# A change to a kernel

A Trainium2 kernel in raw Bass. Each change is traced through the code before it is run; then its result is given, and at the end why.

## The inputs

The reference program's inputs, by name, type and shape:

~~~text
dense_ctx: float32 [2048, 16]
ids: int32 [2048, 16]
tbl_0: float32 [1000, 256]
tbl_1: float32 [1000, 256]
tbl_2: float32 [1250, 256]
tbl_3: float32 [12500, 256]
tbl_4: float32 [1000, 256]
tbl_5: float32 [1250, 256]
tbl_6: float32 [1250, 256]
tbl_7: float32 [1000, 256]
tbl_8: float32 [1000, 256]
tbl_9: float32 [12500, 256]
tbl_10: float32 [1000, 256]
tbl_11: float32 [1000, 256]
tbl_12: float32 [12500, 256]
tbl_13: float32 [12500, 256]
tbl_14: float32 [12500, 256]
tbl_15: float32 [1000, 256]
W_top1: float32 [64, 512]
b_top1: float32 [512]
W_top2: float32 [512, 256]
b_top2: float32 [256]
W_top3: float32 [256, 1]
L0_rec_Ws: float32 [3, 16, 256]
L0_rec_bs: float32 [3, 16]
~~~

## The kernel

This version passes the check below. Lines that stand in the diff are not repeated here, as marked.

~~~python
# ... lines 1 to 7 stand in the diff
NB = B // P
NC = E // P
FB = 4
NK = F // FB
COLS = F * P
BANK = FB * P
PIECE = FB * BANK
ROWS = 2 * O
FF = F * F
LAST = NB - 1
STEPS = NB + 1
PAIRS = [(f, g, c) for f, g in ((0, 1), (0, 2), (1, 2), (0, 3), (1, 3), (2, 3)) for c in range(NC)]
NP = len(PAIRS)
# ... lines 21 to 33 stand in the diff
    return NK * NC * t + NC * block_order(t).index(k) + c + 1
def pair(t, f, g, c):
# ... lines 36 to 41 stand in the diff
    for n, (first, tiles) in enumerate(CHUNKS):
# ... lines 43 to 60 stand in the diff
    ctx = ExitStack()
    with ctx:
        def sb(name, shape, dt=f32):
            return ctx.enter_context(nc.sbuf_tensor(name, shape, dt))
        def sem(name):
            return ctx.enter_context(nc.semaphore(name))
        gathered = sb("gathered", [P, 2, F, E])
        xt = sb("xt", [P, 2, NC, COLS])
        squares = sb("squares", [P, NC, COLS])
        prods = sb("prods", [P, RING, PIECE])
        inner = sb("inner", [P, NC, NK, 2, 3 * P])
        relus = sb("relus", [P, RELUS, BANK])
        u_all = sb("u_all", [P, BANK])
# ... lines 74 to 91 stand in the diff
        bt2 = sb("bt2", [P, 2])
        h1 = sb("h1", [P, 4, WIDE])
# ... lines 94 to 100 stand in the diff
        top_loaded = sem("top_loaded")
        rows_loaded = [[sem(f"rows_loaded{r}{k}") for k in range(NK)] for r in range(2)]
        bias_ready = sem("bias_ready")
        sum_cleared = sem("sum_cleared")
        block_done = sem("block_done")
        xt_ready = sem("xt_ready")
        pair_ready = sem("pair_ready")
        pair_done = sem("pair_done")
        first_inner_ready = sem("first_inner_ready")
        inner_ready = sem("inner_ready")
        inner_done = sem("inner_done")
        squares_ready = sem("squares_ready")
        squares_done = sem("squares_done")
        clip_ready = sem("clip_ready")
        added = sem("added")
        zs_ready = sem("zs_ready")
        u_done = sem("u_done")
        u_ready = sem("u_ready")
        u_here = [sem(f"u_here{r}") for r in range(2)]
        u_next = [sem(f"u_next{r}") for r in range(2)]
# ... lines 121 to 127 stand in the diff
        top_done = sem("top_done")
# ... lines 129 to 141 stand in the diff
            return ap.rearrange("p (f b) -> p f b", f=FB).unsqueeze(2).to_broadcast([P, FB, FB, P])
        def over_f(ap):
            return ap.rearrange("p (g b) -> p g b", g=FB).unsqueeze(1).to_broadcast([P, FB, FB, P])
        def piece(ap):
            return ap.rearrange("p (f g b) -> p f g b", f=FB, g=FB)
        def inner_product(engine, t, d, k0):
            x = xt[:, t % 2, :, :].rearrange("p c (k n) -> p c k n", k=NK)[:, :, k0:, :]
            n = P * (FB - d)
            into = inner[:, :, k0:, min(d, 2) - 1, :]
            into = into[:, :, :, 2 * P:3 * P] if d == 3 else into[:, :, :, 0:n]
            return engine.tensor_tensor(into, x[:, :, :, 0:n], x[:, :, :, P * d:P * d + n], ALU.mult)
        @block.gpsimd
        def _(pool):
            pool.wait_ge(idx_loaded, 16)
            def gather(t):
                for k in block_order(t):
                    if t >= 2:
                        pool.wait_ge(block_done, turn(t - 2, k, NC - 1))
                    for f in range(FB * k, FB * (k + 1)):
                        pool.indirect_dma_start(
                            out=gathered[:, t % 2, f, :], out_offset=None, in_=tables[f],
                            in_offset=bass.IndirectOffsetOnAxis(ap=idx[:, F * t + f:F * t + f + 1].bitcast(u32),
                                                                axis=0),
                        ).then_inc(rows_loaded[t % 2][k], 16)
            def inner_products(t):
                pool.wait_ge(xt_ready, NK * NC * (t + 1))
                pool.wait_ge(inner_done, t)
                for d in range(1, FB):
                    inner_product(nc.gpsimd, t, d, 0).then_inc(inner_ready, 1)
            for t in range(3):
                gather(t)
            for t in range(1, NB):
                inner_products(t)
                if t + 2 < NB:
                    gather(t + 2)
        @block.sync
        def _(sp):
# ... lines 179 to 199 stand in the diff
                sp.dma_start(out[first:first + tiles, :].rearrange("a p -> (a p)").unsqueeze(0),
# ... lines 201 to 218 stand in the diff
        def _(dve):
            nc.vector.memset(ps_sum[:, 0:P], 0.0).then_inc(sum_cleared, 1)
            nc.vector.memset(ztop[:, LAST, :], 0.0).then_inc(cleared, 1)
            nc.vector.memset(u_sb[:, 0, :], 0.0).then_inc(cleared, 1)
            dve.wait_ge(consts_loaded, 16 * NCONST)
            nc.vector.tensor_tensor(bias0x2[:], bias0_sb[:], bias0_sb[:], ALU.add).then_inc(bias_ready, 1)
            def product(t, n):
                f, g, c = PAIRS[n]
                dve.wait_ge(xt_ready, max(turn(t, f, c), turn(t, g, c)))
                if NP * t + n >= RING:
                    dve.wait_ge(pair_done, NP * t + n - RING + 1)
                nc.vector.tensor_tensor(piece(prods[:, (NP * t + n) % RING, :]), over_f(x_bank(g, c)[:, :]),
                                        over_g(columns(t, f, c)), ALU.mult).then_inc(pair_ready, 1)
# ... lines 232 to 260 stand in the diff
            act.wait_ge(bias_ready, 1)
            def evacuate(t, k, c):
                act.wait_ge(block_done, turn(t, k, c))
                if t >= 2 and k == 0 and c == 0:
                    act.wait_ge(pair_ready, NP * (t - 1))
                    act.wait_ge(inner_ready, (FB - 1) * (t - 2))
                if t >= 1 and k == 0 and c == 0:
                    act.wait_ge(u_done, t)
                nc.scalar.activation(columns(t, k, c), x_bank(k, c)[:, :], ACT.Copy).then_inc(xt_ready, 1)
            def square(t):
# ... lines 271 to 276 stand in the diff
                if group == "squares":
                    act.wait_ge(squares_done, t + 1)
                elif group == "inner":
                    act.wait_ge(inner_done, t + 1)
                else:
                    act.wait_ge(pair_done, NP * t + 4 * ("ABC".index(group) + 1))
                if n >= RELUS:
                    act.wait_ge(added, n - RELUS + 1)
                width = {"squares": 2 * P, "inner": 3 * P}.get(group, BANK)
                bank = ps_misc if group in ("squares", "inner") else ps_pairs
                once = group == "squares"
                nc.scalar.activation(relus[:, n % RELUS, 0:width], bank[:, 0:width], ACT.Relu,
                                     bias=(bias0_sb if once else bias0x2)[:, 0:1],
                                     scale=1.0 if once else 2.0).then_inc(clip_ready, 1)
            def keep_sums(s):
# ... lines 292 to 312 stand in the diff
                if j < 4:
                    done = nc.scalar.activation(h1[:, j, 0:width], bank[:, 0:width], ACT.Relu, bias=bt1[:, j:j + 1])
                elif j < 6:
                    done = nc.scalar.activation(h2[:, j - 4, 0:width], bank[:, 0:width], ACT.Relu,
                                                bias=bt2[:, j - 4:j - 3])
                else:
                    if n:
                        act.wait_ge(stored, 16 * n)
                    done = nc.scalar.activation(y[0:1, 0:width], bank[0:1, 0:width], ACT.Copy)
                done.then_inc(top_ready, 1)
# ... lines 323 to 378 stand in the diff
        @block.tensor
        def _(pe):
            pe.wait_ge(ident_loaded, 16)
            def transposes(t, k, c):
                r = t % 2
                pe.wait_ge(rows_loaded[r][k], 16 * FB * (t // 2 + 1))
                if k == 2:
                    pe.wait_ge(xt_ready, turn(t, 0, c))
                elif k == 3:
                    pe.wait_ge(pair_ready, pair(t, 0, 1, c))
                elif t:
                    pe.wait_ge(pair_ready, pair(t - 1, k + 1, k + 2, c))
                for i in range(FB):
                    last = nc.tensor.transpose(x_bank(k, c)[:, P * i:P * (i + 1)],
                                               gathered[:, r, FB * k + i, P * c:P * (c + 1)], ident[:])
                last.then_inc(block_done, 1)
            def misc_free(t, what):
                if what == "u":
                    if t:
                        pe.wait_ge(clip_ready, clipped(t - 1, "inner"))
                elif what == "squares":
                    pe.wait_ge(u_ready, t + 1)
                else:
                    pe.wait_ge(clip_ready, clipped(t, "squares"))
            def contract(t, n):
                part, group = n // 2 % 2, n // 4
                c = n % NC
                pe.wait_ge(pair_ready, NP * t + n + 1)
                if n % 4 == 0 and (t or group):
                    pe.wait_ge(clip_ready, clipped(t, "ABC"[group - 1]) if group else clipped(t - 1, "C"))
                for q in range(FB):
                    last = nc.tensor.matmul(ps_pairs[ROWS * q:ROWS * (q + 1), :], w0_sb[:, part, c, :],
                                            prods[:, (NP * t + n) % RING, BANK * q:BANK * (q + 1)],
                                            start=(part == c == 0), stop=(part == 1 and c == NC - 1))
                last.then_inc(pair_done, 1)
            def contract_squares(t):
                misc_free(t, "squares")
                for c in range(NC):
                    pe.wait_ge(squares_ready, NC * t + c + 1)
                    for part in range(2):
                        for q in range(FB):
                            f = FB * q + 2 * part
                            last = nc.tensor.matmul(ps_misc[ROWS * q:ROWS * (q + 1), 0:2 * P], w0_sb[:, part, c, :],
                                                    squares[:, c, P * f:P * (f + 2)],
                                                    start=(part == c == 0), stop=(part == 1 and c == NC - 1))
                last.then_inc(squares_done, 1)
            def contract_inner(t):
                misc_free(t, "inner")
                if top_jobs(t):
                    n, j, _ = top_jobs(t)[-1]
                    pe.wait_ge(top_ready, NJOBS * n + j + 1)
                if t:
                    pe.wait_ge(inner_ready, (FB - 1) * t)
                else:
                    pe.wait_ge(first_inner_ready, FB - 1)
                for part in range(2):
                    for c in range(NC):
                        for q in range(FB):
                            last = nc.tensor.matmul(ps_misc[ROWS * q:ROWS * (q + 1), 0:3 * P], w0_sb[:, part, c, :],
                                                    inner[:, c, q, part, :],
                                                    start=(part == c == 0), stop=(part == 1 and c == NC - 1))
                last.then_inc(inner_done, 1)
            def add_sums(t, group):
# ... lines 442 to 482 stand in the diff
                for c in range(NC):
                    for j in range(NK):
                        last = nc.tensor.matmul(ps_misc[ROWS * j:ROWS * (j + 1), :], wu_sb[:, c, :],
                                                columns(s, j, c), start=(c == 0), stop=(c == NC - 1))
                last.then_inc(u_done, 1)
            def top(n, j, part=None):
# ... lines 489 to 512 stand in the diff
                into = bank[:, 0:width] if j < 6 else bank[0:ROWS, 0:width]
                for c in range(count) if part is None else [part]:
                    pe.wait_ge(top_ready, NJOBS * n + (c + 1 if j < 6 else 5 + c))
                    m = weights[:, c, P * (j - 4):P * (j - 3)] if j < 6 else weights[:, c, :]
                    done = nc.tensor.matmul(into, m, h[:, c, 0:width], start=(c == 0), stop=(c == count - 1))
                    if c == count - 1:
                        done.then_inc(top_done, 1)
            def top_slot(t, slot):
                jobs = top_jobs(t)
                if len(jobs) == 4:
                    top(*jobs[slot][:2])
                elif jobs:
                    n, j, count = jobs[0]
                    if slot < count:
                        top(n, j, slot)
            for k in range(3):
                for c in range(NC):
# ... lines 530 to 605 stand in the diff
    import numpy as np
    import concourse.bacc as bacc
    from concourse import mybir as mb
    from concourse.bass_utils import run_bass_kernel_spmd
    f4 = np.float32
    get = lambda n: np.asarray(inputs[n])
    Ws, bs = get("L0_rec_Ws"), get("L0_rec_bs")
    wt = Ws.reshape(L, O, NC, P).transpose(3, 2, 0, 1)
    o = np.arange(O)
    w0 = np.zeros((P, 2, NC, ROWS), f4)
    w0[:, 0, :, :O] = w0[:, 1, :, O:] = wt[:, :, 0]
# ... lines 617 to 634 stand in the diff
        "ids": np.ascontiguousarray(get("ids").reshape(NB, P, F).transpose(1, 0, 2)).reshape(P, NB * F),
        "dense": np.ascontiguousarray(get("dense_ctx").T).reshape(DENSE, NB, P),
# ... lines 637 to 648 stand in the diff
        "b_top2": np.ascontiguousarray(get("b_top2").reshape(2, P).T),
    }
    nc = bacc.Bacc("TRN2", target_bir_lowering=False, num_devices=1)
    aps = [nc.dram_tensor(f"in_{n}", a.shape, mb.dt.from_np(a.dtype), kind="ExternalInput").ap()
           for n, a in arrays.items()]
    out = nc.dram_tensor("out_y", (NB, P), mb.dt.float32, kind="ExternalOutput").ap()
    tower(nc, aps[:F], *aps[F:], out)
    r = run_bass_kernel_spmd(nc, [{f"in_{n}": a for n, a in arrays.items()}], core_ids=[0])
    return np.asarray(r.results[0]["out_y"]).reshape(B, 1)
~~~

## The check

Each version is built for the chip and then run in the instruction-level simulator with its race detector on. The run must end, and the outputs must be finite and agree with the reference within bounds. A version can fail by a data race, a semaphore race, a deadlock, NaN or inf, wrong values, a read of memory that it has not written, or a refusal by the build. The simulator fills memory that was never written with NaN and refuses most reads of bytes that still belong to an earlier tile.

## Change 1, to the kernel above

~~~diff
--- before.py
+++ after.py
@@ -1,7 +1,6 @@
 import concourse.bass as bass
 from concourse import mybir
 from contextlib import ExitStack
-from itertools import chain
 B, F, E, L, O = 2048, 16, 256, 3, 16
 DENSE, H1, H2 = 16, 512, 256
 P = 128
@@ -21,13 +20,16 @@
 RING = 4
 ZRING = 2
 NZ = NK
+LAYER_AFTER = (4, 5, 7, 8)
 GROUPS = ["A", "squares", "B", "inner", "C"]
 NG = len(GROUPS)
 RELUS = 2
-CHUNKS = [(0, 4), (4, 4), (8, 4), (12, 2), (14, 1), (15, 1)]
+LAST_STEP = NB
+CHUNKS = [(0, 4), (4, 4), (8, 4), (12, 2), (14, 2)]
 NCHUNK = len(CHUNKS)
 NJOBS = 7
 WIDE = 4 * P
+TOP_ROWS = L * O + DENSE
 def block_order(t):
     return (0, 1, 2, 3) if t == 0 else (0, 2, 1, 3)
 def turn(t, k, c):
@@ -36,6 +38,8 @@
     return NP * t + PAIRS.index((f, g, c)) + 1
 def clipped(t, group):
     return NG * t + GROUPS.index(group) + 1
+def layer_pieces(s):
+    return NZ // 2 if s == LAST_STEP else NZ
 def top_jobs(t):
     size = [1] * 4 + [4] * 2 + [2]
     jobs = []
@@ -43,18 +47,13 @@
         start = first + tiles + 2
         if tiles == 4:
             jobs += [(n, j, size[j]) for j in range(NJOBS) if t == min(NB, start + max(0, j - 3))]
-        elif t == start and t < STEPS + 1:
-            jobs += [(n, j, size[j]) for j in range(NJOBS)]
     return jobs
 def moves(s):
-    z0 = [(0, O, s)] if s < NB else []
-    z1 = [(ROWS * q + O, O, s - 1) for q in range(1, FB)] if 1 <= s <= NB else []
-    z2 = [(ROWS * q, O, s - 2) for q in range(1, FB)] if 2 <= s <= NB else []
-    return z0 + z1 + z2
+    return [(layer, s - layer) for layer in range(L) if 0 <= s - layer < NB]
 def moved(s):
     return 16 * sum(len(moves(i)) for i in range(s + 1))
-def tower(nc, tables, ids, dense, w0, wu, bias0, bias12, identity, pick0, pick12, select, w_top1, w_top2, w_top3,
-          b_top1, b_top2, out):
+def tower(nc, tables, ids, dense, w0, wu, bias0, bias12, identity, pick0, pick12, join, w_top1, w_z2, w_top2,
+          w_top3, b_top1, b_top2, out):
     f32, i32, u32 = mybir.dt.float32, mybir.dt.int32, mybir.dt.uint32
     ALU = mybir.AluOpType
     ACT = mybir.ActivationFunctionType
@@ -74,18 +73,21 @@
         u_sb = sb("u_sb", [P, 2, BANK])
         zprods = sb("zprods", [P, ZRING, PIECE])
         zs = sb("zs", [P, 2, P])
-        ztop = sb("ztop", [P, NB, P])
+        zc = sb("zc", [TOP_ROWS, 2, P])
+        zb = sb("zb", [P, F * P])
+        ztop = sb("ztop", [TOP_ROWS, NB, P])
         idx = sb("idx", [P, NB * F], i32)
         w0_sb = sb("w0_sb", [P, 2, NC, ROWS])
         wu_sb = sb("wu_sb", [P, NC, ROWS])
         bias0_sb = sb("bias0_sb", [P, 1])
         bias0x2 = sb("bias0x2", [P, 1])
-        bias12_sb = sb("bias12_sb", [P, 1])
+        bias12_sb = sb("bias12_sb", [P, 2])
         ident = sb("ident", [P, P])
         pick0_sb = sb("pick0_sb", [P, ROWS])
-        pick12_sb = sb("pick12_sb", [P, ROWS])
-        select_sb = sb("select_sb", [P, F, P])
-        wt1 = sb("wt1", [P, 2, H1])
+        pick12_sb = sb("pick12_sb", [P, 2, ROWS])
+        join_sb = sb("join_sb", [P, TOP_ROWS])
+        wt1 = sb("wt1", [TOP_ROWS, H1])
+        wz2 = sb("wz2", [P, H1])
         wt2 = sb("wt2", [P, 4, H2])
         wt3 = sb("wt3", [P, 2, ROWS])
         bt1 = sb("bt1", [P, 4])
@@ -94,7 +96,8 @@
         h2 = sb("h2", [P, 2, WIDE])
         y = sb("y", [1, WIDE])
         ps = [ctx.enter_context(nc.psum_tensor(f"ps{i}", [P, BANK], f32)) for i in range(8)]
-        ps_x, ps_pairs, ps_misc, ps_z, ps_sum = ps[0:4], ps[4], ps[5], ps[6], ps[7]
+        ps_x, ps_pairs, ps_misc, ps_u, ps_sum = ps[0:4], ps[4], ps[5], ps[6], ps[7]
+        z_dram = [nc.dram_tensor(f"z_dram{r}", (ROWS, P), f32).ap() for r in range(2)]
         idx_loaded = sem("idx_loaded")
         ident_loaded = sem("ident_loaded")
         consts_loaded = sem("consts_loaded")
@@ -121,7 +124,11 @@
         cleared = sem("cleared")
         dense_loaded = sem("dense_loaded")
         z_moved = sem("z_moved")
-        z_done = sem("z_done")
+        z_joined = sem("z_joined")
+        zc_ready = sem("zc_ready")
+        z_written = sem("z_written")
+        zb_here = sem("zb_here")
+        step_u_ready = sem("step_u_ready")
         zprods_ready = sem("zprods_ready")
         zclip_ready = sem("zclip_ready")
         zadded = sem("zadded")
@@ -129,13 +136,13 @@
         top_ready = sem("top_ready")
         stored = sem("stored")
         block = ctx.enter_context(nc.Block())
-        NCONST, NTOP = 7, 5
+        NCONST, NTOP = 7, 6
         def x_bank(k, c):
             return ps_x[c if k % 2 == 0 else NC + c]
-        def z_bank(s, i):
-            return ps_z if i == 0 or s < NB - 1 else ps_x[i - 1]
         def top_bank(n, j):
-            return (ps_misc, ps_pairs, *ps_x, ps_z)[j] if n == NCHUNK - 1 else ps_misc
+            if n < NCHUNK - 2:
+                return ps_misc
+            return (ps_misc, ps_pairs, *ps_x, ps_pairs)[j]
         def columns(t, k, c):
             return xt[:, t % 2, c, BANK * k:BANK * (k + 1)]
         def over_g(ap):
@@ -179,21 +186,36 @@
             sp.dma_start(idx[:], ids).then_inc(idx_loaded, 16)
             sp.dma_start(ident[:], identity).then_inc(ident_loaded, 16)
             for dst, src in ((w0_sb[:], w0), (wu_sb[:], wu), (bias0_sb[:], bias0), (bias12_sb[:], bias12),
-                             (pick0_sb[:], pick0), (pick12_sb[:], pick12), (select_sb[:], select)):
+                             (pick0_sb[:], pick0), (pick12_sb[:], pick12), (join_sb[:], join)):
                 sp.dma_start(dst, src).then_inc(consts_loaded, 16)
             sp.wait_ge(cleared, 2)
-            sp.dma_start(ztop[O:ROWS, :, :], dense).then_inc(dense_loaded, 16)
-            for dst, src in ((wt1[:], w_top1), (wt2[:], w_top2), (wt3[:], w_top3), (bt1[:], b_top1),
+            sp.dma_start(ztop[L * O:TOP_ROWS, :, :], dense).then_inc(dense_loaded, 16)
+            for dst, src in ((wt1[:], w_top1), (wz2[:], w_z2), (wt2[:], w_top2), (wt3[:], w_top3), (bt1[:], b_top1),
                              (bt2[:], b_top2)):
                 sp.dma_start(dst, src).then_inc(top_loaded, 16)
-            def move_u(s, layer, into, landed):
+            def move_u(s, layer, half, into, landed):
                 for j in range(NK):
-                    rows = slice(ROWS * j + O * layer, ROWS * j + O * (layer + 1))
-                    sp.dma_start(u_sb[rows, into % 2, :], u_all[rows, :]).then_inc(landed, 16)
+                    rows, to = ROWS * j + O * layer, ROWS * j + O * half
+                    sp.dma_start(u_sb[to:to + O, into % 2, :], u_all[rows:rows + O, :]).then_inc(landed, 16)
+            def repeat_z(s):
+                sp.wait_ge(zc_ready, s + 1)
+                sp.dma_start(z_dram[s % 2], zc[0:ROWS, s % 2, :]).then_inc(z_written, 16)
+                sp.wait_ge(z_written, 16 * (s + 1))
+                if s:
+                    sp.wait_ge(zprods_ready, NZ * s)
+                for half in range(2):
+                    if s == LAST_STEP:
+                        z = z_dram[s % 2][O + O // 2 * half:O + O // 2 * (half + 1), :]
+                    else:
+                        z = z_dram[s % 2][O * half:O * (half + 1), :]
+                    z = z.rearrange("g b -> (g b)")
+                    for j in range(NK):
+                        to = ROWS * j + O * half
+                        sp.dma_start(zb[to:to + O, 0:z.shape[0]], z.partition_broadcast(O)).then_inc(zb_here, 16)
             def move_z(s):
-                sp.wait_ge(zs_ready, s + 1)
-                for row, rows, t in moves(s):
-                    sp.dma_start(ztop[row:row + rows, t, :], zs[row:row + rows, s % 2, :]).then_inc(z_moved, 16)
+                for layer, t in moves(s):
+                    rows = slice(O * layer, O * (layer + 1))
+                    sp.dma_start(ztop[rows, t, :], zc[rows, s % 2, :]).then_inc(z_moved, 16)
             def store(n):
                 first, tiles = CHUNKS[n]
                 sp.wait_ge(top_ready, NJOBS * (n + 1))
@@ -201,18 +223,22 @@
                              y[:, 0:P * tiles]).then_inc(stored, 16)
             for t in range(NB + 2):
                 if t:
+                    repeat_z(t - 1)
                     move_z(t - 1)
                 if t < NB:
                     sp.wait_ge(u_ready, t + 1)
                     if t >= 2:
-                        sp.wait_ge(zprods_ready, NZ * (t - 1))
-                    move_u(t, 0, t, u_here[t % 2])
+                        sp.wait_ge(step_u_ready, t - 1)
+                    move_u(t, 0, 0, t, u_here[t % 2])
                     if t:
-                        sp.wait_ge(zprods_ready, NZ * t)
-                    move_u(t, 1, t + 1, u_next[(t + 1) % 2])
+                        sp.wait_ge(step_u_ready, t)
+                    move_u(t, 1, 1, t + 1, u_next[(t + 1) % 2])
+                    if t == LAST:
+                        move_u(t, 1, 0, LAST_STEP, u_here[LAST_STEP % 2])
                 for n, j, _ in top_jobs(t):
                     if j == NJOBS - 1:
                         store(n)
+            store(NCHUNK - 2)
             store(NCHUNK - 1)
             sp.wait_ge(stored, 16 * NCHUNK)
         @block.vector
@@ -232,29 +258,23 @@
             def layer_product(s, i):
                 n = NZ * s + i
                 if i == 0:
-                    if s < NB:
-                        dve.wait_ge(u_here[s % 2], 16 * NK * (s // 2 + 1))
-                    if s:
-                        dve.wait_ge(u_next[s % 2], 16 * NK * ((s + 1) // 2))
-                dve.wait_ge(z_done, n + 1)
+                    dve.wait_ge(zb_here, 16 * 2 * NK * (s + 1))
+                    dve.wait_ge(step_u_ready, s + 1)
                 if n >= ZRING:
                     dve.wait_ge(zadded, n - ZRING + 1)
-                nc.vector.tensor_tensor(piece(zprods[:, n % ZRING, :]), over_f(z_bank(s, i)[:, :]),
-                                        over_g(u_sb[:, s % 2, :]), ALU.mult).then_inc(zprods_ready, 1)
+                nc.vector.tensor_tensor(piece(zprods[:, n % ZRING, :]), over_f(zb[:, BANK * i:BANK * (i + 1)]),
+                                        over_g(ps_u[:, :]), ALU.mult).then_inc(zprods_ready, 1)
             for t in range(NB):
-                for i in range(NZ):
-                    product(t, 2 * i)
-                    product(t, 2 * i + 1)
-                    if t:
-                        layer_product(t - 1, i)
-                if t == 0:
-                    dve.wait_ge(xt_ready, NK * NC)
-                    for d in range(1, FB):
-                        inner_product(nc.vector, 0, d, 0).then_inc(first_inner_ready, 1)
-                for n in range(2 * NZ, NP):
+                for n in range(NP):
+                    if t == 0 and n == 8:
+                        dve.wait_ge(xt_ready, NK * NC)
+                        for d in range(1, FB):
+                            inner_product(nc.vector, 0, d, 0).then_inc(first_inner_ready, 1)
                     product(t, n)
+                    if t and n in LAYER_AFTER:
+                        layer_product(t - 1, LAYER_AFTER.index(n))
             for s in (NB - 1, NB):
-                for i in range(NZ):
+                for i in range(layer_pieces(s)):
                     layer_product(s, i)
         @block.scalar
         def _(act):
@@ -271,6 +291,7 @@
                 if t:
                     act.wait_ge(squares_done, t)
                 for c in range(NC):
+                    act.wait_ge(xt_ready, turn(t, 3, c))
                     nc.scalar.activation(squares[:, c, :], xt[:, t % 2, c, :], ACT.Square).then_inc(squares_ready, 1)
             def clip(t, group):
                 n = clipped(t, group) - 1
@@ -292,21 +313,32 @@
                 act.wait_ge(sum_cleared, 1)
                 act.wait_ge(added, NG * min(s + 1, NB))
                 if s:
-                    act.wait_ge(zadded, NZ * s)
+                    act.wait_ge(zadded, NZ * (s - 1) + layer_pieces(s - 1))
+                nc.scalar.activation(zs[:, s % 2, :], ps_sum[:, 0:P], ACT.Copy).then_inc(zs_ready, 1)
+            def keep_z(s):
+                act.wait_ge(z_joined, s + 1)
                 if s >= 2:
+                    act.wait_ge(z_written, 16 * s)
                     act.wait_ge(z_moved, moved(s - 1))
-                nc.scalar.activation(zs[:, s % 2, :], ps_sum[:, 0:P], ACT.Copy).then_inc(zs_ready, 1)
+                nc.scalar.activation(zc[:, s % 2, :], ps_sum[0:TOP_ROWS, P:2 * P], ACT.Copy).then_inc(zc_ready, 1)
             def keep_u(s):
                 act.wait_ge(u_done, s + 1)
                 if s:
                     act.wait_ge(u_here[(s - 1) % 2], 16 * NK * ((s - 1) // 2 + 1))
                     act.wait_ge(u_next[s % 2], 16 * NK * ((s + 1) // 2))
                 nc.scalar.activation(u_all[:, :], ps_misc[:, :], ACT.Copy).then_inc(u_ready, 1)
+            def step_u(s):
+                act.wait_ge(u_here[s % 2], 16 * NK * (s // 2 + 1))
+                if s:
+                    act.wait_ge(u_next[s % 2], 16 * NK * ((s + 1) // 2))
+                    act.wait_ge(zprods_ready, NZ * s)
+                nc.scalar.activation(ps_u[:, :], u_sb[:, s % 2, :], ACT.Copy).then_inc(step_u_ready, 1)
             def layer_clip(s, i):
                 n = NZ * s + i
                 act.wait_ge(zprods_ready, n + 1)
                 z = zprods[:, n % ZRING, :]
-                nc.scalar.activation(z, z, ACT.Relu, bias=bias12_sb[:, 0:1]).then_inc(zclip_ready, 1)
+                bias = bias12_sb[:, 1:2] if s == LAST_STEP else bias12_sb[:, 0:1]
+                nc.scalar.activation(z, z, ACT.Relu, bias=bias).then_inc(zclip_ready, 1)
             def top(n, j):
                 act.wait_ge(top_done, NJOBS * n + j + 1)
                 bank, width = top_bank(n, j), P * CHUNKS[n][1]
@@ -323,56 +355,73 @@
             for k in range(3):
                 for c in range(NC):
                     evacuate(0, k, c)
-            for t in range(NB + 2):
-                steady, steps = t < NB, t >= 1
-                if 1 <= t <= NB:
+            def top_slot(t, slot):
+                jobs = top_jobs(t)
+                if len(jobs) == 4:
+                    top(*jobs[slot][:2])
+                elif jobs and slot == jobs[0][2] - 1:
+                    top(*jobs[0][:2])
+            for t in range(NB):
+                steps = t >= 1
+                if steps:
                     clip(t - 1, "C")
-                if 1 <= t < NB:
                     evacuate(t, 1, 1)
-                if steps:
                     keep_sums(t - 1)
-                if t >= NB:
-                    layer_clip(t - 1, 0)
-                    layer_clip(t - 1, 1)
-                    for n, j, _ in top_jobs(t):
-                        top(n, j)
-                    layer_clip(t - 1, 2)
-                    layer_clip(t - 1, 3)
-                    continue
                 evacuate(t, 3, 0)
+                if steps:
+                    keep_z(t - 1)
                 evacuate(t, 3, 1)
-                if steps:
-                    layer_clip(t - 1, 0)
-                keep_u(t)
                 square(t)
                 clip(t, "A")
+                keep_u(t)
+                if t == 0:
+                    step_u(0)
+                if steps:
+                    layer_clip(t - 1, 0)
+                if t + 1 < NB:
+                    evacuate(t + 1, 0, 0)
+                clip(t, "squares")
+                if top_jobs(t):
+                    act.wait_ge(top_loaded, 16 * NTOP)
+                top_slot(t, 0)
+                if t + 1 < NB:
+                    evacuate(t + 1, 0, 1)
                 if steps:
                     layer_clip(t - 1, 1)
-                clip(t, "squares")
-                jobs = top_jobs(t)
-                first_layer = len(jobs) == 4
-                if jobs:
-                    act.wait_ge(top_loaded, 16 * NTOP)
-                if first_layer:
-                    top(*jobs[0][:2])
-                    top(*jobs[1][:2])
+                top_slot(t, 1)
                 if t + 1 < NB:
-                    for k in (0, 2):
-                        for c in range(NC):
-                            evacuate(t + 1, k, c)
+                    evacuate(t + 1, 2, 0)
+                    evacuate(t + 1, 2, 1)
+                top_slot(t, 2)
+                clip(t, "B")
+                top_slot(t, 3)
                 if steps:
                     layer_clip(t - 1, 2)
-                if first_layer:
-                    top(*jobs[2][:2])
-                    top(*jobs[3][:2])
-                elif jobs:
-                    top(*jobs[0][:2])
-                clip(t, "B")
+                clip(t, "inner")
                 if steps:
                     layer_clip(t - 1, 3)
-                clip(t, "inner")
+                    step_u(t)
                 if t + 1 < NB:
                     evacuate(t + 1, 1, 0)
+            clip(LAST, "C")
+            keep_sums(NB - 1)
+            keep_z(NB - 1)
+            for n, j, _ in top_jobs(NB):
+                top(n, j)
+            layer_clip(NB - 1, 0)
+            for j in range(4):
+                top(NCHUNK - 2, j)
+            layer_clip(NB - 1, 1)
+            top(NCHUNK - 2, 4)
+            layer_clip(NB - 1, 2)
+            top(NCHUNK - 2, 5)
+            layer_clip(NB - 1, 3)
+            step_u(LAST_STEP)
+            keep_sums(LAST_STEP)
+            keep_z(LAST_STEP)
+            top(NCHUNK - 2, 6)
+            for i in range(layer_pieces(LAST_STEP)):
+                layer_clip(LAST_STEP, i)
             keep_sums(NB + 1)
             for j in range(NJOBS):
                 top(NCHUNK - 1, j)
@@ -442,41 +491,30 @@
                 n = clipped(t, group) - 1
                 pe.wait_ge(clip_ready, n + 1)
                 if group == "A" and t:
-                    pe.wait_ge(zs_ready, t)
+                    pe.wait_ge(zc_ready, t)
                 count = {"squares": 2, "inner": 3}.get(group, FB)
                 for i in range(count):
                     last = nc.tensor.matmul(ps_sum[0:ROWS, 0:P], pick0_sb[:], relus[:, n % RELUS, P * i:P * (i + 1)],
                                             start=(group == "A" and i == 0), stop=(group == "C" and i == count - 1))
-                    if i == count - 1:
-                        last.then_inc(added, 1)
-                    yield
-            def repeat_z(s, i):
-                if i == 0:
-                    pe.wait_ge(zs_ready, s + 1)
-                if NZ * s + i:
-                    pe.wait_ge(zprods_ready, NZ * s + (i if s < NB - 1 else 0))
-                if s == NB - 1 and i:
-                    pe.wait_ge(pair_ready, NP * NB)
-                for g in range(FB):
-                    last = nc.tensor.matmul(z_bank(s, i)[:, P * g:P * (g + 1)], select_sb[:, FB * i + g, :],
-                                            zs[:, s % 2, :], start=(g == 0), stop=(g == FB - 1),
-                                            skip_group_check=True)
-                last.then_inc(z_done, 1)
-            def add_layer(s, i, *sums):
+                last.then_inc(added, 1)
+            def join_z(s):
+                pe.wait_ge(zs_ready, s + 1)
+                nc.tensor.matmul(ps_sum[0:TOP_ROWS, P:2 * P], join_sb[:], zs[:, s % 2, :], start=True,
+                                 stop=True).then_inc(z_joined, 1)
+            def add_layer(s, i):
                 n = NZ * s + i
                 pe.wait_ge(zclip_ready, n + 1)
-                beside = chain(*sums)
+                if i == 0:
+                    pe.wait_ge(zc_ready, s + 1)
+                pick = pick12_sb[:, 1, :] if s == LAST_STEP else pick12_sb[:, 0, :]
+                end = F * layer_pieces(s)
                 for m in range(F):
                     x = F * i + m
                     q = 1 + x % 3
-                    last = nc.tensor.matmul(ps_sum[ROWS * q:ROWS * (q + 1), 0:P], pick12_sb[:],
+                    last = nc.tensor.matmul(ps_sum[ROWS * q:ROWS * (q + 1), 0:P], pick,
                                             zprods[:, n % ZRING, P * m:P * (m + 1)],
-                                            start=(x < 3), stop=(x >= FB * F - 3))
-                    if q == 3:
-                        next(beside, None)
+                                            start=(x < 3), stop=(x >= end - 3))
                 last.then_inc(zadded, 1)
-                for _ in beside:
-                    pass
             def make_u(s):
                 misc_free(s, "u")
                 pe.wait_ge(xt_ready, NK * NC * (s + 1))
@@ -489,24 +527,28 @@
                 first, tiles = CHUNKS[n]
                 bank, width = top_bank(n, j), P * tiles
                 last_chunk = n == NCHUNK - 1
-                if part in (None, 0) and not last_chunk:
-                    if NJOBS * n + j:
-                        pe.wait_ge(top_ready, NJOBS * n + j)
+                if part in (None, 0):
+                    if n < NCHUNK - 2:
+                        if NJOBS * n + j:
+                            pe.wait_ge(top_ready, NJOBS * n + j)
+                    elif j in (0, 6):
+                        pe.wait_ge(top_ready, NJOBS * n + (j if j == 6 else 0))
                     if j == 0:
                         pe.wait_ge(top_loaded, 16 * NTOP)
                         pe.wait_ge(dense_loaded, 16)
-                        pe.wait_ge(z_moved, moved(first + tiles + 1))
-                    t = first + tiles + 2 + (max(0, j - 3) if tiles == 4 else 0)
-                    if t < NB:
+                        pe.wait_ge(z_moved, moved(min(first + tiles + 1, LAST_STEP)))
+                    t = first + tiles + 2 + max(0, j - 3)
+                    if n < NCHUNK - 2 and t < NB:
                         pe.wait_ge(clip_ready, clipped(t, "squares"))
                 if j < 4:
-                    rows = slice(P * j, P * (j + 1))
-                    done = nc.tensor.matmul(bank[:, 0:width], wt1[:, 0, rows],
+                    done = nc.tensor.matmul(bank[:, 0:width], wt1[:, P * j:P * (j + 1)],
                                             ztop[:, first:first + tiles, :].rearrange("p a b -> p (a b)"),
                                             start=True, stop=not last_chunk)
                     if last_chunk:
-                        done = nc.tensor.matmul(bank[:, 0:width], wt1[:, 1, rows], zs[:, (NB + 1) % 2, :],
-                                                start=False, stop=True)
+                        if j == 0:
+                            pe.wait_ge(zs_ready, NB + 2)
+                        done = nc.tensor.matmul(bank[:, width - P:width], wz2[:, P * j:P * (j + 1)],
+                                                zs[:, (NB + 1) % 2, :], start=False, stop=True)
                     done.then_inc(top_done, 1)
                     return
                 weights, h, count = (wt2, h1, 4) if j < 6 else (wt3, h2, 2)
@@ -530,76 +572,73 @@
                     transposes(0, k, c)
             pe.wait_ge(consts_loaded, 16 * NCONST)
             pe.wait_ge(sum_cleared, 1)
-            for t in range(NB + 2):
-                steps = t >= 1
-                if 1 <= t <= NB:
+            for t in range(NB):
+                steps, more = t >= 1, t + 1 < NB
+                if steps:
                     contract(t - 1, NP - 1)
-                if 1 <= t < NB:
                     transposes(t, 1, 1)
-                if 1 <= t <= NB:
-                    for _ in add_sums(t - 1, "C"):
-                        pass
-                if steps:
-                    repeat_z(t - 1, 0)
-                if t >= NB:
-                    for i in range(1, NZ):
-                        repeat_z(t - 1, i)
-                    add_layer(t - 1, 0)
-                    add_layer(t - 1, 1)
-                    for n, j, _ in top_jobs(t):
-                        top(n, j)
-                    add_layer(t - 1, 2)
-                    add_layer(t - 1, 3)
-                    continue
-                for c in range(NC):
-                    transposes(t, 3, c)
-                    contract(t, c)
-                make_u(t)
-                if steps:
-                    repeat_z(t - 1, 1)
-                    add_layer(t - 1, 0)
+                    add_sums(t - 1, "C")
+                contract(t, 0)
+                transposes(t, 3, 0)
+                if steps:
+                    join_z(t - 1)
+                contract(t, 1)
+                transposes(t, 3, 1)
                 contract(t, 2)
                 contract(t, 3)
+                make_u(t)
+                contract(t, 4)
+                if more:
+                    transposes(t + 1, 0, 0)
                 contract_squares(t)
-                if steps:
-                    add_layer(t - 1, 1, add_sums(t, "A"))
-                    repeat_z(t - 1, 2)
-                else:
-                    for _ in add_sums(t, "A"):
-                        pass
                 top_slot(t, 0)
-                contract(t, 4)
+                contract(t, 5)
+                add_sums(t, "A")
+                if steps:
+                    add_layer(t - 1, 0)
+                if more:
+                    transposes(t + 1, 0, 1)
                 top_slot(t, 1)
-                if t + 1 < NB:
-                    transposes(t + 1, 0, 0)
-                contract(t, 5)
-                if t + 1 < NB:
-                    for k, c in ((0, 1), (2, 0), (2, 1)):
-                        transposes(t + 1, k, c)
+                if more:
+                    transposes(t + 1, 2, 0)
+                contract(t, 6)
+                add_sums(t, "squares")
+                if steps:
+                    add_layer(t - 1, 1)
+                if more:
+                    transposes(t + 1, 2, 1)
                 top_slot(t, 2)
-                if steps:
-                    add_layer(t - 1, 2, add_sums(t, "squares"))
-                    repeat_z(t - 1, 3)
-                else:
-                    for _ in add_sums(t, "squares"):
-                        pass
+                contract(t, 7)
                 top_slot(t, 3)
-                contract(t, 6)
-                contract(t, 7)
+                add_sums(t, "B")
+                if steps:
+                    add_layer(t - 1, 2)
+                contract(t, 8)
                 contract_inner(t)
-                if steps:
-                    add_layer(t - 1, 3, add_sums(t, "B"))
-                else:
-                    for _ in add_sums(t, "B"):
-                        pass
-                contract(t, 8)
-                for _ in add_sums(t, "inner"):
-                    pass
                 contract(t, 9)
+                add_sums(t, "inner")
+                if steps:
+                    add_layer(t - 1, 3)
                 contract(t, 10)
-                if t + 1 < NB:
+                if more:
                     transposes(t + 1, 1, 0)
-            pe.wait_ge(zs_ready, STEPS + 1)
+            contract(LAST, NP - 1)
+            add_sums(LAST, "C")
+            join_z(NB - 1)
+            for n, j, _ in top_jobs(NB):
+                top(n, j)
+            add_layer(NB - 1, 0)
+            for j in range(4):
+                top(NCHUNK - 2, j)
+            add_layer(NB - 1, 1)
+            top(NCHUNK - 2, 4)
+            add_layer(NB - 1, 2)
+            top(NCHUNK - 2, 5)
+            add_layer(NB - 1, 3)
+            join_z(LAST_STEP)
+            top(NCHUNK - 2, 6)
+            for i in range(layer_pieces(LAST_STEP)):
+                add_layer(LAST_STEP, i)
             for j in range(NJOBS):
                 top(NCHUNK - 1, j)
 def kernel(**inputs):
@@ -617,18 +656,19 @@
     wu = np.ascontiguousarray(wt[:, :, 1:]).reshape(P, NC, ROWS)
     pick0 = np.zeros((FB, 2, O, ROWS), f4)
     pick0[:, :, o, o] = 1
-    pick12 = np.zeros((FB, 2, O, ROWS), f4)
-    pick12[:, 0, o, O + o] = 1
-    pick12[:, 1, o, o] = 1
-    select = np.zeros((FB, 2, O, F, FB, 2, O), f4)
-    for g in range(F):
-        select[0, 0, g, g, :, 0, :] = 1
-        select[1:, 1, g, g, :, 1, :] = 1
+    pick12 = np.zeros((FB, 2, O, 2, ROWS), f4)
+    pick12[:, 0, o, 0, O + o] = 1
+    pick12[:, 1, o, 0, o] = 1
+    pick12[:, :, o, 1, o] = 1
+    join = np.zeros((FB, 2, O, TOP_ROWS), f4)
+    join[0, 0, o, o] = 1
+    join[1:, 1, o, O + o] = 1
+    join[1:, 0, o, 2 * O + o] = 1
     w1 = get("W_top1")
-    w_top1 = np.zeros((FB, 2, O, 2, H1), f4)
-    w_top1[0, 0, :, 0], w_top1[0, 1, :, 0] = w1[:O], w1[L * O:]
-    w_top1[1:, 1, :, 0] = w1[O:2 * O]
-    w_top1[1:, 0, :, 0] = w_top1[1:, 0, :, 1] = w1[2 * O:3 * O]
+    w_z2 = np.zeros((FB, 2, O, H1), f4)
+    w_z2[1:, 0] = w1[2 * O:3 * O]
+    bias12 = np.zeros((FB, 2, O, 2), f4)
+    bias12[..., 0], bias12[..., 1] = bs[1:], bs[2]
     w_top3 = np.zeros((P, 2, ROWS), f4)
     w_top3[:, :, 0] = get("W_top3").reshape(2, P).T
     arrays = {f"tbl_{f}": get(f"tbl_{f}") for f in range(F)} | {
@@ -637,12 +677,13 @@
         "w0": w0,
         "wu": wu,
         "bias0": np.ascontiguousarray(np.broadcast_to(bs[0], (P // O, O))).reshape(P, 1),
-        "bias12": np.ascontiguousarray(np.broadcast_to(bs[1:].reshape(1, 2 * O), (FB, 2 * O))).reshape(P, 1),
+        "bias12": bias12.reshape(P, 2),
         "identity": np.eye(P, dtype=f4),
         "pick0": pick0.reshape(P, ROWS),
-        "pick12": pick12.reshape(P, ROWS),
-        "select": select.reshape(P, F, P),
-        "w_top1": w_top1.reshape(P, 2, H1),
+        "pick12": pick12.reshape(P, 2, ROWS),
+        "join": join.reshape(P, TOP_ROWS),
+        "w_top1": w1,
+        "w_z2": w_z2.reshape(P, H1),
         "w_top2": np.ascontiguousarray(get("W_top2").reshape(4, P, H2).transpose(1, 0, 2)),
         "w_top3": w_top3,
         "b_top1": np.ascontiguousarray(get("b_top1").reshape(4, P).T),
~~~

### Trace

1. Hunks in order.
- `chain` import dropped. Constants: `LAYER_AFTER`, `LAST_STEP`=16, five `CHUNKS`, `TOP_ROWS`=64, `layer_pieces`. `top_jobs` and `moves` rewritten.
- SBUF: `zc`, `zb`, `join_sb`, `wz2` new; `select_sb` gone; `ztop`, `wt1`, `bias12_sb`, `pick12_sb` reshaped. PSUM bank 6 becomes `ps_u`. DRAM: `z_dram`.
- Semaphores: `z_done` out; `z_joined`, `zc_ready`, `z_written`, `zb_here`, `step_u_ready` in. `top_bank` altered.
- SP: `repeat_z`, new `move_z`, `move_u` with `half`. DVE: `layer_product` from `zb` and `ps_u`, new order. ACT: `keep_z`, `step_u`, new order. PE: `join_z`, `add_layer`, `top`, new order. Host: `pick12`, `join`, `w_z2`, `bias12`.

2. Space, since the sum is large. `gathered`, `xt` and `prods` take 98304 bytes; `squares` 16384, `inner` 24576, `relus` 4096, `u_all` 2048, `u_sb` 4096, `zprods` 16384: 165888. `zs`+`zc` 2048, `zb`+`ztop` 16384, `idx` 1024: 185344. Small weights, identity, picks and join about 1936, `wt1`+`wz2` 4096, `wt2`+`wt3` 4352, biases 24, `h1` 8192, `h2` 4096, `y` 2048: about 210088. The Trainium skill's SBUF page gives about 208 KiB (212992), so about 2.9 KB remains.

3. Load counts: constants are w0, wu, bias0, bias12, pick0, pick12, join = 7 = `NCONST`. The top list has 6 entries = `NTOP`.

4. Does `join_z` destroy an open sum in bank 7? It writes rows 0:64, columns P:2P, with `start=True`, clearing bits in quadrants 0 and 1. `keep_sums(s)` first waits `added` and `zadded, NZ*(s-1)+layer_pieces(s-1)`: 64 at s=16, 66 at s=17. `join_z` waits `zs_ready, s+1`, so both groups are finished. Later writers wait: group A has `pe.wait_ge(zc_ready, t)`, `add_layer` has `zc_ready, s+1`. No collision with ACT's reads.

5. Values. `zs` rows 0:16 are z0, rows 32q+16+o z1 parts, rows 32q+o z2 parts; `join` maps them to 0:16, 16:32, 32:48. At s=0 rows 32 up are the memset zeros. `moves(0)` is one, `moves(1)` two, a middle step three, `moves(16)` gives (1,15),(2,14). The bogus z2 for t=-1 is excluded. z2(15) stays zero in `ztop` from the LAST memset and enters through `w_z2` and `zs[:, 1, :]` after `zs_ready, 18`.

6. Last step. Half 0 takes z1 rows 16:24, half 1 rows 24:32; both halves of `u_sb[:,0]` get layer 1 of tile 15. Eight z rows per half make 1024 columns, two pieces. `pick12` index 1 sends both halves to column o, and bias column 1 is `bs[2]`. `end`=32, so stop falls at x=29,30,31, one per q. Complete.

7. `zb` and `z_dram`. Eight DMAs per step give 128, matching `16 * 2 * NK * (s + 1)`. Rewriting `zb` waits `zprods_ready, NZ*s`. `z_dram[s%2]` is reused at s+2; at s+1 SP waited `zprods_ready, NZ*(s+1)`, whose products waited on `zb_here` of s. The read follows `z_written, 16*(s+1)`, the completion wait the DMA page demands.

8. `zc` reuse: `keep_z(s)` waits `z_written, 16*s` and `moved(s-1)`, which more than covers the readers of s-2. Step s increments cannot precede it, as they need `zc_ready, s+1`.

9. `u_sb` and `ps_u`. `move_u(t,0,0,t)` overwrites the buffer of `step_u(t-2)` under `step_u_ready, t-1`; the u_next move waits `step_u_ready, t`. At t=15 the extra move raises `u_here[0]` to 9*64, exactly the demand of `step_u(16)`; `u_next[0]` reaches 8*64. `step_u` waits `zprods_ready, NZ*s` before overwriting `ps_u`. ACT writes fp32 PSUM and DVE reads one PSUM and one SBUF input: legal.

10. Deadlock, middle trip t=5. ACT: C clip, evacuate(1,1), keep_sums(4), evacuate(3,0), keep_z(4). PE meets C sums, contract 0, transposes(3,0), join: compatible. SP then does repeat_z(4); DVE reaches L0 after product 4 with `step_u_ready, 5` from the end of trip 4. PE add_layer 0 follows contract 5. L2 needs add_layer 0, L3 needs add_layer 1; contract 8 needs product 8, which only sits behind L2. ACT's B clip needs contract 7 and A's sum, both ahead of PE's B sum. `clip inner` needs contract_inner, whose tops are already on ACT. The loop advances.

11. Does the moved evacuation order match? PE transposes 00,01,20,21,10 then 11,30,31; ACT evacuates in that sequence, agreeing with `turn`. T(t+1,0,0) waits product 4, after contract 4; T(2,c) waits its evacuation. Trip 0: DVE's inner products at n==8 wait xt_ready 8, which ACT supplies before its first clip. The added `turn(t,3,c)` wait closes square's read of `xt`.

12. Tops. Chunk 0 starts at t=6, j 4,5,6 at 7,8,9; chunk 2 at 14, with j 5 and 6 at t=16. PE slots and ACT slots end on the same slot; `contract_inner` waits the last one. `store(2)` on SP waits top_ready 21, met before anything ACT needs from SP at t=17.

13. Tail. top(3,0) waits top_ready 21 and moved(15), issued by SP at t=16. Banks ps_x are free since contract(15,11) waited all products. top(3,6) reuses ps_pairs after top_ready 27. top(4,0) waits 28, covering every shared bank; its z_moved is moved(16), from SP t=17. No cycle.

14. In the last chunk the first matmul covers columns 0:256 with `stop=False`, the second only 128:256 with `stop=True`. Is the first half harmed? The PSUM page says `last_mm` has no observable effect and bits are per column, so columns 0:128 keep tile 14's full sum. Whether a group check objects to a half that was never stopped is not shown by the printed lines; the second output lies inside the range that was started.

15. Operands: `wt1` and `ztop` both have 64 partitions from 0; join's output is 64 rows by 128. `w1` rows are z0, z1, z2, dense, as `ztop`. `partition_broadcast(O)` repeats a contiguous DRAM row, which a source may do.

16. Weighing: no fault was found on any schedule. The riskiest new access is the `zb` round trip through DRAM, closed by `sp.wait_ge(z_written, 16 * (s + 1))` and `sp.wait_ge(zprods_ready, NZ * s)`. Residual risk lies in the half-stopped group of the last chunk and the tight space. The forecast is a pass.

Verdict before the run: it passes the check (chance of passing: 80 in 100).

### Result

The version passed the check. It also gave the right result on a Trainium2 chip.

## Why change 1 passed

A near version failed with a data race:

~~~text
RaceCondition: Single-core race (core 0)
READ(xt) without proper synchronization with prior op WRITE(xt) which is Activation instruction #5, but this READ is only synchronized with Activation instructions through #4.
Prior Instruction I-2168 : ACT Activation wait:S[block_done]>=5 out=[dt.float32@xt_set+1024:[[8192, 128], [1, 512]]] in=[dt.float32@ps0_set:[[512, 128], [1, 512]], 0, 1, 0] func=ActivationFunctionType.Copy  update:S[xt_ready]++1
Current Instruction I-2175 : ACT Activation out=[dt.float32@squares_set:[[4096, 128], [1, 2048]]] in=[dt.float32@xt_set:[[8192, 128], [1, 2048]], 0, 1, 0] func=ActivationFunctionType.Square  update:S[squares_ready]++1
~~~

From that version to this one:

~~~diff
--- before.py
+++ after.py
@@ -47,5 +47,5 @@
         start = first + tiles + 2
         if tiles == 4:
-            jobs += [(n, j, size[j]) for j in range(NJOBS) if t == start + max(0, j - 3)]
+            jobs += [(n, j, size[j]) for j in range(NJOBS) if t == min(NB, start + max(0, j - 3))]
     return jobs
 def moves(s):
@@ -292,4 +292,5 @@
                     act.wait_ge(squares_done, t)
                 for c in range(NC):
+                    act.wait_ge(xt_ready, turn(t, 3, c))
                     nc.scalar.activation(squares[:, c, :], xt[:, t % 2, c, :], ACT.Square).then_inc(squares_ready, 1)
             def clip(t, group):
~~~

The place most easily broken is the Square that reads `xt` right after evacuations on the same ScalarE queue. In the kernel before the change, `keep_u(t)` ran before `square(t)`. It waited `u_done`, and `make_u` had waited `xt_ready, NK * NC * (s + 1)`, so every write of the tile was known complete. The change puts `square(t)` ahead of `keep_u(t)`, which removes that cover.

The near version's message shows the gap. I-2168 waits `block_done>=5`, which is `turn(0,2,0)`=5: `evacuate(0, 2, 0)`, writing `xt` at 1024. I-2175 squares all 2048 columns of c=0 but is ordered only through Activation #4. Product 1, behind `transposes(0, 3, 1)`, had waited only `turn(0,1,1)`=4.

`act.wait_ge(xt_ready, turn(t, 3, c))` waits 7 for c=0 and 8 for c=1 at t=0, covering writes 1, 3, 5, 7 and 2, 4, 6, 8. The rule, from the message and from the VectorE page, which also measures a stale ScalarE case: issue order does not make a same-engine read-after-write safe.

Hunk 1's `min(NB, ...)` is separate. Chunk 2's j=6 would fall at t=17, which neither PE nor ACT issues, so `top_ready` would stay at 20 and waits for 21 would likely hang (inferred: the near version lacks `min(NB, ...)` too, but its run reports only the race).

The trace in hindsight. Step 11 decides it, "The added `turn(t,3,c)` wait closes square's read of `xt`", but in one clause: it does not say that moving `square` ahead of `keep_u` took away the old cover, and step 16 names the `zb` round trip as riskiest instead. The recounts hold: 210088 bytes, 64 and 66 for `zadded`, 576 on `u_here[0]`, 21, 27 and 28 on `top_ready`. Step 12 places chunk 2's j=6 at t=16 correctly without saying that `min(NB, ...)` is what keeps it issued. The result settles step 14's doubt about the half-stopped group, in the checker and in the chip run, and step 2's space.

To carry over. When a reordering moves a read ahead of a call whose wait indirectly covered earlier writes on the same engine, find which semaphore value now proves those writes complete. On ScalarE and VectorE, queue order alone does not.
